# Edge phase: semaphore waits thinned out, `fall` and `shift` buffered per slot, and the hot-row build split around the value scaling

A Trainium2 kernel in raw Bass, reviewed for correctness before it was run.

## The reference

~~~python
import numpy as np
import jax
import jax.numpy as jnp
def _softmax(x, axis=-1):
    return jax.nn.softmax(x, axis=axis)
def _gelu(x):
    return jax.nn.gelu(x, approximate=True)
def _silu(x):
    return jax.nn.silu(x)
def _sigmoid(x):
    return jax.nn.sigmoid(x)
def _layernorm(x, axis=-1, eps=1e-05):
    m = jnp.mean(x, axis=axis, keepdims=True)
    v = jnp.var(x, axis=axis, keepdims=True)
    return (x - m) / jnp.sqrt(v + eps)
def _scatter_add(tgt, idx, src, axis=0):
    return tgt.at[idx].add(src)
def _segment_sum(src, seg, n):
    return jax.ops.segment_sum(src, seg, n)
kernel_name = 'mk_gnn_preln_d2_gnn_r8_94b1e1'
def setup_inputs(seed: int=0):
    np.random.seed(seed)
    _w = jnp.asarray
    def _rec_inputs():
        import jax
        import jax.numpy as jnp
        _gk = jax.random.key(seed)
        x = -0.0003713 + 1 * jax.random.normal(jax.random.fold_in(_gk, 1), (6250, 256), jnp.float32)
        src = jax.random.randint(jax.random.fold_in(_gk, 2), (200000,), 0, 6250, jnp.int32)
        dst = jnp.minimum((6250 * jax.random.uniform(jax.random.fold_in(_gk, 3), (200000,)) ** 2.0).astype(jnp.int32), 49999)
        _o = jnp.argsort(dst, stable=True)
        src = src[_o]
        dst = dst[_o]
        return (x, src, dst)
    x, src, dst = _rec_inputs()
    def _L0_gnn_setup():
        import jax, jax.numpy as jnp
        import numpy as np
        N, F, H, D = (6250, 256, 4, 64)
        E = 100000
        LN_EPS = 1e-05
        def _layernorm(x, g, b):
            mu = jnp.mean(x, axis=-1, keepdims=True)
            var = jnp.mean(jnp.square(x - mu), axis=-1, keepdims=True)
            return (x - mu) * jax.lax.rsqrt(var + LN_EPS) * g + b
        key = jax.random.key(seed)
        ks = jax.random.split(key, 12)
        s = 1.0 / np.sqrt(F)
        return {'feat': jax.random.normal(ks[0], (N, F), dtype=jnp.float32), 'src': jax.random.randint(ks[1], (E,), 0, N, dtype=jnp.int32), 'dst': jax.random.randint(ks[2], (E,), 0, N, dtype=jnp.int32), 'Wq': jax.random.uniform(ks[3], (F, H * D), jnp.float32, -s, s), 'Wk': jax.random.uniform(ks[4], (F, H * D), jnp.float32, -s, s), 'Wv': jax.random.uniform(ks[5], (F, H * D), jnp.float32, -s, s), 'ln_g': jnp.ones((F,), jnp.float32), 'ln_b': jnp.zeros((F,), jnp.float32), 'W1': jax.random.uniform(ks[6], (F, 4 * F), jnp.float32, -s, s), 'b1': jnp.zeros((4 * F,), jnp.float32), 'alpha': jnp.full((4 * F,), 0.25, jnp.float32), 'W2': jax.random.uniform(ks[7], (4 * F, F), jnp.float32, -s / 2.0, s / 2.0), 'b2': jnp.zeros((F,), jnp.float32)}
    _L0_gnn_all = _L0_gnn_setup()
    _L0_gnn_in = {k: v for k, v in _L0_gnn_all.items() if k in ('Wq', 'Wk', 'Wv', 'ln_g', 'ln_b', 'W1', 'b1', 'alpha', 'W2', 'b2')}
    del _L0_gnn_all
    def _L1_gnn_setup():
        import jax, jax.numpy as jnp
        import numpy as np
        N, IN_CH, HEADS, OUT_CH, E = (6250, 256, 4, 64, 100000)
        key = jax.random.key(seed)
        k1, k2, k3, k4, k5 = jax.random.split(key, 5)
        x = jax.random.normal(k1, (N, IN_CH), dtype=jnp.float32)
        edge_index = jax.random.randint(k2, (2, E), 0, N, dtype=jnp.int64)
        bw = float(np.sqrt(6.0 / (IN_CH + HEADS * OUT_CH)))
        ba = float(np.sqrt(6.0 / (HEADS + OUT_CH)))
        weight = jax.random.uniform(k3, (IN_CH, HEADS * OUT_CH), jnp.float32, -bw, bw)
        attn_l = jax.random.uniform(k4, (HEADS, OUT_CH), jnp.float32, -ba, ba)
        attn_r = jax.random.uniform(k5, (HEADS, OUT_CH), jnp.float32, -ba, ba)
        return {'x': x, 'edge_index': edge_index, 'weight': weight, 'attn_l': attn_l, 'attn_r': attn_r}
    _L1_gnn_all = _L1_gnn_setup()
    _L1_gnn_in = {k: v for k, v in _L1_gnn_all.items() if k in ('weight', 'attn_l', 'attn_r')}
    del _L1_gnn_all
    return {'x': x, 'src': src, 'dst': dst, 'L0_gnn_Wq': _L0_gnn_in['Wq'], 'L0_gnn_Wk': _L0_gnn_in['Wk'], 'L0_gnn_Wv': _L0_gnn_in['Wv'], 'L0_gnn_ln_g': _L0_gnn_in['ln_g'], 'L0_gnn_ln_b': _L0_gnn_in['ln_b'], 'L0_gnn_W1': _L0_gnn_in['W1'], 'L0_gnn_b1': _L0_gnn_in['b1'], 'L0_gnn_alpha': _L0_gnn_in['alpha'], 'L0_gnn_W2': _L0_gnn_in['W2'], 'L0_gnn_b2': _L0_gnn_in['b2'], 'L1_gnn_weight': _L1_gnn_in['weight'], 'L1_gnn_attn_l': _L1_gnn_in['attn_l'], 'L1_gnn_attn_r': _L1_gnn_in['attn_r']}
def reference(x, src, dst, L0_gnn_Wq, L0_gnn_Wk, L0_gnn_Wv, L0_gnn_ln_g, L0_gnn_ln_b, L0_gnn_W1, L0_gnn_b1, L0_gnn_alpha, L0_gnn_W2, L0_gnn_b2, L1_gnn_weight, L1_gnn_attn_l, L1_gnn_attn_r):
    import jax
    import jax.numpy as jnp
    def _L0_gnn_ref(feat, src, dst, Wq, Wk, Wv, ln_g, ln_b, W1, b1, alpha, W2, b2):
        import jax, jax.numpy as jnp
        import numpy as np
        N, F, H, D = (6250, 256, 4, 64)
        E = 100000
        LN_EPS = 1e-05
        def _layernorm(x, g, b):
            mu = jnp.mean(x, axis=-1, keepdims=True)
            var = jnp.mean(jnp.square(x - mu), axis=-1, keepdims=True)
            return (x - mu) * jax.lax.rsqrt(var + LN_EPS) * g + b
        feat_c = jax.lax.stop_gradient(feat)
        q = (feat @ Wq).reshape(N, H, D)
        k = (feat_c @ Wk).reshape(N, H, D)
        v = (feat_c @ Wv).reshape(N, H, D)
        e = jnp.einsum('ehd,ehd->eh', k[src], q[dst]) / jnp.sqrt(jnp.float32(H * D))
        emax = jax.ops.segment_max(e, dst, num_segments=N)
        ex = jnp.exp(e - emax[dst])
        denom = jax.ops.segment_sum(ex, dst, num_segments=N)
        a = ex / denom[dst]
        m = v[src] * a[..., None]
        ft2 = jax.ops.segment_sum(m, dst, num_segments=N).reshape(N, F)
        rst = ft2 + feat
        rst = _layernorm(rst, ln_g, ln_b)
        h = rst @ W1 + b1
        h = jnp.where(h > 0, h, alpha * h)
        ffn = h @ W2 + b2
        rst = _layernorm(rst + ffn, ln_g, ln_b)
        return rst
    def _L1_gnn_ref(x, edge_index, weight, attn_l, attn_r):
        import jax, jax.numpy as jnp
        import numpy as np
        N, IN_CH, HEADS, OUT_CH, E = (6250, 256, 4, 64, 100000)
        heads, out_ch = attn_l.shape
        n = x.shape[0]
        xt = jnp.matmul(x, weight).reshape(-1, heads, out_ch)
        row, col = (edge_index[0], edge_index[1])
        alpha_l = jnp.einsum('ehd,hd->eh', xt[row], attn_l)
        alpha_r = jnp.einsum('ehd,hd->eh', xt[col], attn_r)
        alpha = jax.nn.softmax(jax.nn.leaky_relu(alpha_l + alpha_r, 0.01), axis=1)
        tmp = jnp.einsum('nh,nhd->nd', alpha[:n], xt[col[:n]])
        out = jnp.broadcast_to(tmp[:, None, :], (n, heads, out_ch))
        return out.reshape(n, heads * out_ch)
    edge_index = jnp.stack([src, dst])
    h = jnp.maximum(_layernorm(x, axis=-1), 0.0)
    x = x + _L0_gnn_ref(h, src, dst, L0_gnn_Wq, L0_gnn_Wk, L0_gnn_Wv, L0_gnn_ln_g, L0_gnn_ln_b, L0_gnn_W1, L0_gnn_b1, L0_gnn_alpha, L0_gnn_W2, L0_gnn_b2)
    h = jnp.maximum(_layernorm(x, axis=-1), 0.0)
    x = x + _L1_gnn_ref(h, edge_index, L1_gnn_weight, L1_gnn_attn_l, L1_gnn_attn_r)
    return x
_drawn_inputs = setup_inputs
def setup_inputs(seed=0):
    import zlib
    import numpy as np
    out = dict(_drawn_inputs(seed))
    spreads = {'L0_gnn_ln_g': (1.0, 0.2),
     'L0_gnn_ln_b': (0.0, 0.1),
     'L0_gnn_b1': (0.0, 0.382),
     'L0_gnn_alpha': (0.25, 0.6),
     'L0_gnn_b2': (0.0, 0.1)}
    factors = {'L0_gnn_Wq': 8.0, 'L0_gnn_Wk': 8.0}
    for name, (base, spread) in spreads.items():
        noise = np.random.default_rng([zlib.crc32(name.encode()), seed]).standard_normal(out[name].shape)
        drawn = base * np.exp(spread * noise) if base else spread * noise
        out[name] = jnp.asarray(drawn.astype(out[name].dtype))
    for name, factor in factors.items():
        out[name] = (out[name] * factor).astype(out[name].dtype)
    return out
~~~

## The kernel before

This version passed the check below.

Parts that the change does not touch are left out, as marked.

~~~python
import concourse.bass as bass
from concourse import mybir
from contextlib import ExitStack
fp32 = mybir.dt.float32
i32 = mybir.dt.int32
i16 = mybir.dt.int16
ALU = mybir.AluOpType
ACT = mybir.ActivationFunctionType
AX = mybir.AxisListType.X
P = 128
N, F = 6250, 256
H, D = 4, 64
HID = 4 * F
E = 200000
NT = -(-N // P)
TAIL = N - (NT - 1) * P
NTE = NT + 1
G = 4
EG = G * P
NG = -(-E // EG)
NROW = NG * G
NCH = -(-NROW // P)
NS = NG + NT - 1
W = D + 1
U = 4
BIG = 2.0 ** 100
PAD_DST = 8191
EPS = 1e-5
SCALE = 1.0 / 16.0
# ... lines 30 to 43 left out
def wait(eng, sem, value):
    if isinstance(value, int) and value <= 0:
        return
    eng.wait_ge(sem, value)
def bcast(ap, axis, n):
    shape = list(ap.shape)
    shape[axis] = n
    return ap.broadcast_to(shape)
def gnn_kernel(nc, x, src, dst, Wq, Wk, Wv, ln_g, ln_b, W1, b1, alpha, W2, b2, weight, attn_l, attn_r, out):
    kv_tab = nc.dram_tensor("kv_tab", (NT * P, 2 * F), fp32, kind="Internal").ap()
    h_tab = nc.dram_tensor("h_tab", (NT * P, F), fp32, kind="Internal").ap()
    xt_tab = nc.dram_tensor("xt_tab", (NT * P, F + H), fp32, kind="Internal").ap()
    al_tab = nc.dram_tensor("al_tab", (NT * P, H), fp32, kind="Internal").ap()
    dst_pad = nc.dram_tensor("dst_pad", (NROW * P,), i16, kind="Internal").ap()
    flag_tab = nc.dram_tensor("flag_tab", (NROW, P), fp32, kind="Internal").ap()
    meta_tab = nc.dram_tensor("meta_tab", (P, NG * 3 * G), fp32, kind="Internal").ap()
    T = Names()
# ... lines 61 to 64 left out
    T.kv_tab, T.h_tab, T.xt_tab, T.al_tab = kv_tab, h_tab, xt_tab, al_tab
    T.dst_pad, T.flag_tab, T.meta_tab = dst_pad, flag_tab, meta_tab
    with ExitStack() as ctx:
        T.arena = ctx.enter_context(nc.sbuf_tensor("arena", [P, 52600], fp32))
        T.psum = ctx.enter_context(nc.psum_tensor("psum", [P, 8, 512], fp32))
# ... lines 70 to 93 left out
def schedule_phase(nc, T):
# ... lines 95 to 120 left out
    with ExitStack() as ctx:
        def sem(name):
            return ctx.enter_context(nc.semaphore(name))
# ... lines 124 to 129 left out
        def _(sp):
            sp.wait_ge(pads_set, 2)
            for lst, tile in ((T.dst, dst_i), (T.src, src_i)):
                sp.dma_start(tile[:, 0:NCH - 1, :], lst[0:(NCH - 1) * P * P].rearrange("(c p f) -> p c f", p=P, f=P)).then_inc(edges_in, 16)
                sp.dma_start(tile[0:full_last, NCH - 1, :], lst[(NCH - 1) * P * P:full * P].rearrange("(p f) -> p f", f=P)).then_inc(edges_in, 16)
                sp.dma_start(tile[full_last:full_last + 1, NCH - 1, 0:rest], lst[full * P:E].unsqueeze(0)).then_inc(edges_in, 16)
            sp.wait_ge(shorts_set, 1)
            sp.dma_start(T.dst_pad[0:(NCH - 1) * P * P].rearrange("(c p f) -> p c f", p=P, f=P), dst_s[:, 0:NCH - 1, :]).then_inc(padded_out, 16)
            sp.dma_start(T.dst_pad[(NCH - 1) * P * P:NROW * P].rearrange("(p f) -> p f", f=P), dst_s[0:rows_last, NCH - 1, :]).then_inc(padded_out, 16)
            sp.wait_ge(flags_set, 1)
            sp.dma_start(T.flag_tab[0:(NCH - 1) * P, :].rearrange("(c p) f -> p c f", p=P), start[:, 0:NCH - 1, :]).then_inc(flags_out, 16)
            sp.dma_start(T.flag_tab[(NCH - 1) * P:NROW, :], start[0:rows_last, NCH - 1, :]).then_inc(flags_out, 16)
            sp.wait_ge(meta_built, 3 * NCH)
            sp.dma_start(T.meta_tab[:, :], meta[:, 0:NG, :].rearrange("p a b -> p (a b)")).then_inc(meta_out, 16)
            sp.wait_ge(meta_out, 16)
            sp.dma_start(last[:, :, :].rearrange("p a b -> p (a b)"), T.meta_tab[P - 1:P, :].broadcast_to([NT - 1, NG * 3 * G])).then_inc(last_in, 16)
            sp.wait_ge(padded_out, 32)
            sp.wait_ge(flags_out, 32)
# ... lines 148 to 154 left out
        def _(v):
# ... lines 156 to 166 left out
            nc.vector.tensor_scalar(c.ident[:, :], iota_row, part[:, 0:1], None, ALU.is_equal).then_inc(consts, 1)
            link(nc.vector.tensor_scalar(limit[:, :], part[:, :], 1.0, float(P), ALU.add, ALU.mult))
            v.wait_ge(edges_in, 6 * 16)
            nc.vector.tensor_copy(dst_s[:, :, :], dst_i[:, :, :]).then_inc(shorts_set, 1)
# ... lines 171 to 182 left out
            link(nc.vector.tensor_scalar(less[:, :], last[:, :, 2 * G - 1], limit[0:NT - 1, 0:1], None, ALU.is_lt))
            link(nc.vector.tensor_reduce(turn[0:NT - 1, :], less[:, :], AX, ALU.add))
            link(nc.vector.tensor_scalar(turn[0:NT - 1, :], turn[0:NT - 1, :], part[0:NT - 1, 0:1], 1.0, ALU.add, ALU.add))
            nc.vector.tensor_scalar(reach[:, :], c.iota[0:NT - 1, 0:NS], turn[0:NT - 1, 0:1], None, ALU.is_ge).then_inc(reached, 1)
            v.wait_ge(nt_counted, 1)
# ... lines 188 to 192 left out
            link(nc.vector.tensor_scalar(part[:, :], part[:, :], -1.0, None, ALU.mult))
            link(nc.vector.tensor_scalar(c.win_nodes[:, :], nt_f[:, :], -float(P), part[:, 0:1], ALU.mult, ALU.add))
            link(nc.vector.tensor_copy(c.nt_row[0:1, 0:NS], nt_f[0:1, :]))
            link(nc.vector.tensor_tensor(ea_f[:, :], c.iota[0:1, 0:NS], nt_f[0:1, :], ALU.subtract))
            link(nc.vector.tensor_copy(c.ea_row[0:1, 0:NS], ea_f[:, :]))
        @block.tensor
# ... lines 199 to 209 left out
def feature_phase(nc, T):
# ... lines 211 to 224 left out
    X = c.acc[:, 0:NT * F].rearrange("p (t f) -> p t f", f=F)
    ps = T.psum
    LOADS = 4
    PER = (NT - 1) // LOADS
    with ExitStack() as ctx:
        def sem(name):
            return ctx.enter_context(nc.semaphore(name))
# ... lines 232 to 246 left out
        def has(t):
            return not isinstance(t, int) or t < NT
        @block.sync
        def _(sp):
# ... lines 251 to 257 left out
            def store_h(t, b):
                sp.wait_ge(h_ready, t + 1)
                sp.dma_start(T.h_tab[bass.ds(t * P, P), :], hs[:, b, :]).then_inc(h_out[b], 16)
            store_h(0, 0)
            store_h(1, 1)
            def body(t, b, turn):
                if has(t + 2):
                    store_h(t + 2, b)
                sp.wait_ge(kv_ready, t + 1)
                rows = T.kv_tab[bass.ds(t * P, P), :]
                sp.dma_start(rows, kv[:, b, :]).then_inc(kv_out[b], 16)
            tiles(sp, body)
# ... lines 270 to 273 left out
        def _(v):
# ... lines 275 to 280 left out
            for k in range(LOADS):
                v.wait_ge(x_in[k], 16)
                with v.Fori(k * PER, (k + 1) * PER) as t:
                    nc.vector.bn_stats(stats[:, bass.ds(t, 1), :].rearrange("p a b -> p (a b)"),
                                       X[:, bass.ds(t, 1), :].rearrange("p a b -> p (a b)")).then_inc(normed, 1)
            v.wait_ge(x_in[LOADS], 16)
            nc.vector.bn_stats(stats[:, NT - 1, :], X[:, NT - 1, :]).then_inc(normed, 1)
            v.wait_ge(normed, NT)
            me, mo, se, so = (stats[:, :, j] for j in (1, 4, 2, 5))
            link(nc.vector.tensor_tensor(mean[:, :], me, mo, ALU.add))
            link(nc.vector.tensor_scalar(mean[:, :], mean[:, :], 0.5, None, ALU.mult))
            link(nc.vector.tensor_tensor(half[:, :], me, mean[:, :], ALU.subtract))
            link(nc.vector.tensor_tensor(half[:, :], half[:, :], half[:, :], ALU.mult))
            link(nc.vector.tensor_tensor(var[:, :], se, so, ALU.add))
            link(nc.vector.scalar_tensor_tensor(var[:, :], var[:, :], 1.0 / F, half[:, :], ALU.mult, ALU.add))
            nc.vector.tensor_scalar(var[:, :], var[:, :], EPS, None, ALU.add).then_inc(var_ready, 1)
            v.wait_ge(std_ready, 1)
            link(nc.vector.reciprocal(rstd[:, :], std[:, :]))
# ... lines 299 to 315 left out
        def _(act):
# ... lines 317 to 319 left out
            def make_h(t, b, turn):
                wait(act, hT_ps, t - 1)
                wait(act, h_out[b], 16 * turn)
                nc.scalar.activation(hs[:, b, :], X[:, bass.ds(t, 1), :].rearrange("p a b -> p (a b)"), ACT.Relu,
                                     bias=nmr[:, bass.ds(t, 1)], scale=rstd[:, bass.ds(t, 1)]).then_inc(h_ready, 1)
            make_h(0, 0, 0)
            make_h(1, 1, 0)
            def body(t, b, turn):
                if has(t + 2):
                    make_h(t + 2, b, turn + 1)
                act.wait_ge(q_ps, t + 1)
                nc.scalar.activation(c.q[:, bass.ds(t, 1), :].rearrange("p a b -> p (a b)"), ps[:, 2 + b, 0:F],
                                     ACT.Copy, scale=SCALE).then_inc(q_ready, 1)
            tiles(act, body)
# ... lines 334 to 357 left out
def edge_phase(nc, T):
    c = T.c
    at = c.base + NTE * F
    def take(shape, dt=fp32):
        nonlocal at
        size = 1
        for n in shape[1:]:
            size *= n
        at += size
        return carve(T.arena, at - size, shape, dt)
    kv = take([P, U, G * 2 * F]).rearrange("p u (g f) -> p u g f", g=G)
    nodes = carve(T.arena, at, [P, U, EG // 2]).rearrange("p u f -> p (u f)").bitcast(i16).rearrange("p (u f) -> p u f", u=U)
    at += U * EG // 2
    hot_w = take([P, U, EG])
    hot_e = take([P, U, EG]).rearrange("p u (g w) -> p u g w", g=G)
    meta = take([P, U, 3 * G])
    flags = take([16, U, P])
    prod = take([P, G, F])
    pv = take([P, U, G * H * W]).rearrange("p u (g h w) -> p u g h w", g=G, h=H)
    score = take([P, 2, G * H])
    runmax = take([16, P])
    ends = take([P, G, H + 1])
    absent = take([P, G])
    local = take([P, G])
    grpmax = take([P, G, H])
    topmax = take([P, H])
    newmax = take([P, 2, H])
    fall = take([P, H])
    shift = take([P, G * H])
    decay = take([P, U, H])
    assert at <= 52600, at
    ps = T.psum
    qe = [ps[:, 2 * b:2 * b + 2, :].rearrange("p b (g f) -> p (b g) f", f=F) for b in range(2)]
    sums = [ps[:, 4 + b, 0:H * W] for b in range(2)]
    scoreT = ps[0:16, 6, 0:P]
    endsT = ps[:, 6, P:P + 16]
    grp = ps[:, 7, 0:G * (H + 1)].rearrange("p (g k) -> p g k", g=G)
    ref = ps[:, 7, 64:64 + G * H]
    acc = c.acc.rearrange("p (t h w) -> p t h w", h=H, w=W)
    LAST = NS + 4
    with ExitStack() as ctx:
        def sem(name):
            return ctx.enter_context(nc.semaphore(name))
        meta_in = [sem(f"meta_in{u}") for u in range(U)]
        rows_in = [sem(f"rows_in{u}") for u in range(U)]
        kv_in = [sem(f"kv_in{u}") for u in range(U)]
        hot_w_ready, hot_e_ready, ends_ready, prod_ready = sem("hot_w_ready"), sem("hot_e_ready"), sem("ends_ready"), sem("prod_ready")
        max_link, max_ready, score_ready, shift_ready = sem("max_link"), sem("max_ready"), sem("score_ready"), sem("shift_ready")
        distance_ready = sem("distance_ready")
        local_ready = sem("local_ready")
        gather_begins, turn_begins = sem("gather_begins"), sem("turn_begins")
        scan_ready, added = sem("scan_ready"), sem("added")
        qe_ready, grp_ready, ref_ready, scoreT_ready, endsT_ready, sums_ready = (
            sem(n) for n in ("qe_ready", "grp_ready", "ref_ready", "scoreT_ready", "endsT_ready", "sums_ready"))
        p_ready, decay_ready, pv_ready, top_set = sem("p_ready"), sem("decay_ready"), sem("pv_ready"), sem("top_set")
        block = ctx.enter_context(nc.Block())
        def loop(eng, total, body, before=None):
            whole = total // U
            for i in range(2 * U):
                body(i, i % U, i // U, before(eng, i) if before and i == 0 else None)
            with eng.Fori(2, whole - 2) as k:
                for u in range(U):
                    body(U * k + u, u, k, before(eng, U * k) if before and u == 0 else None)
            for i in range((whole - 2) * U, total):
                body(i, i % U, i // U, None)
        def load(eng, row, s):
            return eng.value_load(row[0:1, bass.ds(s, 1)] if not isinstance(s, int) else row[0:1, s:s + 1],
                                  min_val=0, max_val=NG - 1 if row is c.ea_row else NT - 1)
        @block.sync
        def _(sp):
            def body(s, u, turn, _):
                ea = load(sp, c.ea_row, s)
                wait(sp, ends_ready, s - U + 1)
                sp.dma_start(meta[:, u, :], T.meta_tab[:, bass.ds(ea * (3 * G), 3 * G)]).then_inc(meta_in[u], 16)
                wait(sp, hot_w_ready, s - U + 1)
                sp.dma_start(nodes[:, u, :], T.dst_pad[bass.ds(ea * EG, EG)].partition_broadcast(P)).then_inc(rows_in[u], 16)
                wait(sp, scan_ready, s - U + 1)
                for g in range(1):
                    fl = T.flag_tab[bass.ds(ea * G, G), :].unsqueeze(1).broadcast_to([G, H, P])
                    sp.dma_start(flags[:, u, :], fl).then_inc(rows_in[u], 16)
            loop(sp, NS, body)
        @block.gpsimd
        def _(pool):
            def body(s, u, turn, _):
                pool.wait_ge(meta_in[u], 16 * (turn + 1))
                wait(pool, pv_ready, s - U + 1)
                pool.sem_inc(gather_begins, 1)
                for g in range(G):
                    pool.indirect_dma_start(out=kv[:, u, g, :], out_offset=None, in_=T.kv_tab[:, :],
                                            in_offset=bass.IndirectOffsetOnAxis(ap=meta[:, u, g:g + 1].bitcast(i32), axis=0),
                                            ).then_inc(kv_in[u], 16)
            loop(pool, NS, body)
        @block.vector
        def _(v):
            links = 4
            nc.vector.memset(newmax[:, :, :], -BIG).then_inc(top_set, 1)
            def body(i, u, turn, _):
                one = isinstance(i, int)
                u1, t1 = (u - 1) % U, turn - (1 if u < 1 else 0)
                if not one or 1 <= i <= NS:
                    v.wait_ge(endsT_ready, i)
                    wait(v, grp_ready, i - 1)
                    nc.vector.tensor_tensor(ends[:, :, 0:H], endsT.rearrange("p (g h) -> p g h", g=G),
                                            bcast(meta[:, u1, 2 * G:3 * G].unsqueeze(2), 2, H), ALU.mult)
                    nc.vector.tensor_scalar(ends[:, :, H:H + 1], meta[:, u1, 2 * G:3 * G].unsqueeze(2), BIG, None, ALU.mult).then_inc(ends_ready, 1)
                if not one or i < NS:
                    v.wait_ge(qe_ready, i + 1)
                    v.wait_ge(kv_in[u], 64 * (turn + 1))
                    wait(v, score_ready, i)
                    nc.vector.tensor_tensor(prod[:, :, :], kv[:, u, :, 0:F], qe[u % 2], ALU.mult).then_inc(prod_ready, 1)
                window = load(v, c.nt_row, i - 4) if not one or i >= 4 else None
                fresh, flush = not one or 1 <= i <= NS, not one or i >= 4
                if flush:
                    v.wait_ge(sums_ready, i - 3)
                    v.wait_ge(decay_ready, i - 3)
                    wait(v, added, i - 4)
                def add_head(h):
                    if flush:
                        a = acc[:, bass.ds(window, 1), h, :].rearrange("p a w -> p (a w)")
                        m = nc.vector.scalar_tensor_tensor(a, a, decay[:, u, h:h + 1], sums[u % 2][:, h * W:(h + 1) * W], ALU.mult, ALU.add)
                        if h == H - 1:
                            m.then_inc(added, 1)
                if fresh:
                    v.wait_ge(grp_ready, i)
                    n0 = links * (i - 1)
                    nc.vector.tensor_scalar(absent[:, :], grp[:, :, H], BIG, None, ALU.subtract).then_inc(max_link, 1)
                add_head(0)
                if fresh:
                    v.wait_ge(max_link, n0 + 1)
                    nc.vector.tensor_tensor(grpmax[:, :, :], grp[:, :, 0:H], bcast(absent[:, :].unsqueeze(2), 2, H), ALU.add).then_inc(max_link, 1)
                add_head(1)
                if fresh:
                    v.wait_ge(max_link, n0 + 2)
                    nc.vector.tensor_reduce(topmax[:, :], grpmax[:, :, :].rearrange("p g h -> p h g"), AX, ALU.max).then_inc(max_link, 1)
                add_head(2)
                if fresh:
                    v.wait_ge(max_link, n0 + 3)
                    wait(v, ref_ready, i - 2)
                    now, before = newmax[:, (u + 1) % 2, :], newmax[:, u % 2, :]
                    new = c.win_new[:, bass.ds(i - 1, 1)]
                    nc.vector.scalar_tensor_tensor(now, before, new, topmax[:, :], ALU.add, ALU.max).then_inc(max_link, 1)
                add_head(3)
                if fresh:
                    v.wait_ge(max_link, n0 + 4)
                    wait(v, decay_ready, i - 1)
                    nc.vector.scalar_tensor_tensor(fall[:, :], before, new, now, ALU.add, ALU.subtract).then_inc(max_ready, 1)
                if not one or i < NS:
                    v.wait_ge(prod_ready, i + 1)
                    nc.vector.tensor_reduce(score[:, u % 2, :], prod[:, :, :].rearrange("p g (h d) -> p (g h) d", h=H), AX, ALU.add).then_inc(score_ready, 1)
                if not one or 1 <= i <= NS:
                    v.wait_ge(ref_ready, i)
                    wait(v, p_ready, i - 1)
                    nc.vector.tensor_tensor(shift[:, :], score[:, (u + 1) % 2, :], ref, ALU.subtract).then_inc(shift_ready, 1)
                if not one or i < NS:
                    nc.vector.tensor_scalar(local[:, :], meta[:, u, G:2 * G], c.win_base[:, bass.ds(i, 1)], None, ALU.subtract).then_inc(local_ready, 1)
                    v.wait_ge(scoreT_ready, i + 1)
                    wait(v, endsT_ready, i)
                    nc.vector.tensor_tensor_scan(runmax[:, :], flags[:, u, :], scoreT, -BIG, ALU.add, ALU.max).then_inc(scan_ready, 1)
                    wait(v, sums_ready, i - U + 1)
                    v.wait_ge(local_ready, i + 1)
                    nc.vector.tensor_tensor(hot_e[:, u, :, :], bcast(c.iota[:, 0:P].unsqueeze(1), 1, G),
                                            bcast(local[:, :].unsqueeze(2), 2, P), ALU.is_equal).then_inc(hot_e_ready, 1)
            v.wait_ge(top_set, 1)
            loop(v, LAST, body)
        @block.scalar
        def _(act):
            def build_hot_w(s, u, turn):
                act.wait_ge(rows_in[u], 32 * (turn + 1))
                wait(act, ref_ready, s - U + 1)
                nc.scalar.activation(hot_w[:, u, :], nodes[:, u, :], ACT.Square, bias=c.win_nodes[:, bass.ds(s, 1)]).then_inc(distance_ready, 1)
                act.wait_ge(distance_ready, s + 1)
                nc.scalar.activation(hot_w[:, u, :], hot_w[:, u, :], ACT.Relu, bias=1.0, scale=-1.0).then_inc(hot_w_ready, 1)
            for s in range(U):
                build_hot_w(s, s, 0)
            def body(s, u, turn, _):
                act.wait_ge(shift_ready, s + 1)
                wait(act, sums_ready, s - U + 1)
                nc.scalar.activation(pv[:, u, :, :, D:W].rearrange("p g h w -> p (g h w)"), shift[:, :], ACT.Exp).then_inc(p_ready, 1)
                act.wait_ge(max_ready, s + 1)
                wait(act, added, s - U + 1)
                nc.scalar.activation(decay[:, u, :], fall[:, :], ACT.Exp).then_inc(decay_ready, 1)
                act.wait_ge(p_ready, s + 1)
                for g in range(G):
                    for h in range(H):
                        m = nc.scalar.activation(pv[:, u, g, h, 0:D], kv[:, u, g, F + h * D:F + (h + 1) * D], ACT.Copy,
                                                 scale=pv[:, u, g, h, D:W])
                m.then_inc(pv_ready, 1)
                if not isinstance(s, int) or s + U < NS:
                    build_hot_w(s + U, u, turn + 1)
            loop(act, NS, body)
        @block.tensor
        def _(pe):
            nts = {}
            def queries(s, u, window):
                pe.wait_ge(hot_w_ready, s + 1)
                wait(pe, prod_ready, s - 1)
                qw = c.q[:, bass.ds(window, 1), :].rearrange("p a f -> p (a f)")
                for g in range(G):
                    m = nc.tensor.matmul(qe[u % 2][:, g, :], hot_w[:, u, g * P:(g + 1) * P], qw, start=True, stop=True)
                m.then_inc(qe_ready, 1)
            def body(i, u, turn, _):
                one = isinstance(i, int)
                u1, u3 = (u - 1) % U, (u - 3) % U
                if one and i == 0:
                    queries(0, 0, load(pe, c.nt_row, 0))
                if not one or 1 <= i <= NS:
                    pe.wait_ge(ends_ready, i)
                    pe.wait_ge(hot_e_ready, i)
                    wait(pe, max_ready, i - 1)
                    for g in range(G):
                        m = nc.tensor.matmul(grp[:, g, :], hot_e[:, u1, g, :], ends[:, g, :], start=True, stop=True)
                    m.then_inc(grp_ready, 1)
                if not one or i + 1 < NS:
                    queries(i + 1, (u + 1) % U, load(pe, c.nt_row, i + 1))
                if not one or 1 <= i <= NS:
                    pe.wait_ge(max_ready, i)
                    wait(pe, shift_ready, i - 1)
                    for g in range(G):
                        m = nc.tensor.matmul(ref[:, g * H:(g + 1) * H], hot_w[:, u1, g * P:(g + 1) * P], newmax[:, (u + 1) % 2, :], start=True, stop=True)
                    m.then_inc(ref_ready, 1)
                if not one or i < NS:
                    pe.wait_ge(score_ready, i + 1)
                    wait(pe, scan_ready, i)
                    nc.tensor.transpose(scoreT, score[:, u % 2, :], c.ident[:, :]).then_inc(scoreT_ready, 1)
                def sum_tiles(tiles):
                    for g in tiles:
                        m = nc.tensor.matmul(sums[(u + 1) % 2], hot_e[:, u3, g, :], pv[:, u3, g, :, :].rearrange("p h w -> p (h w)"),
                                             start=(g == 0), stop=(g == G - 1))
                        if g == G - 1:
                            m.then_inc(sums_ready, 1)
                due = not one or 3 <= i < NS + 3
                if due:
                    pe.wait_ge(pv_ready, i - 2)
                    wait(pe, added, i - 4)
                    sum_tiles(range(0, G // 2))
                if not one or i < NS:
                    pe.wait_ge(scan_ready, i + 1)
                    wait(pe, ends_ready, i)
                    pe.sem_inc(turn_begins, 1)
                    nc.tensor.transpose(endsT, runmax[:, :], c.ident[0:16, 0:16]).then_inc(endsT_ready, 1)
                if due:
                    sum_tiles(range(G // 2, G))
            loop(pe, LAST, body)
def node_phase(nc, T):
    c = T.c
    at = c.base
    def take(shape, dt=fp32):
        nonlocal at
        size = 1
        for n in shape[1:]:
            size *= n
        at += size
        return carve(T.arena, at - size, shape, dt)
    KF, KH = F // P, HID // P
    w1 = take([P, KF, HID])
    w2 = take([P, KH, F])
    wx = take([P, KF, F + 2 * H])
    att = take([P, 2, F])
    attw = take([P, F])
    gain, shift, b2 = take([P, F]), take([P, F]), take([P, F])
    b1, slope = take([P, KH]), take([P, KH])
    c.edge_src = take([P, NT], i32)
# ... lines 620 to 642 left out
    def tile_of(view, t):
        return view[:, bass.ds(t, 1), :].rearrange("p a f -> p (a f)")
    with ExitStack() as ctx:
        def sem(name):
            return ctx.enter_context(nc.semaphore(name))
# ... lines 648 to 668 left out
        def window(j, back):
            return not isinstance(j, int) or back <= j < NT + back
        @block.sync
        def _(sp):
            for tile, src in ((w1, T.W1.rearrange("(k p) n -> p k n", p=P)), (w2, T.W2.rearrange("(k p) n -> p k n", p=P)),
                              (wx[:, :, 0:F], T.weight.rearrange("(k p) n -> p k n", p=P)),
                              (att[:, 0, :], T.attn_r.rearrange("h d -> (h d)").partition_broadcast(P)),
                              (att[:, 1, :], T.attn_l.rearrange("h d -> (h d)").partition_broadcast(P)),
                              (gain, T.ln_g.partition_broadcast(P)), (shift, T.ln_b.partition_broadcast(P)), (b2, T.b2.partition_broadcast(P)),
                              (b1, T.b1.rearrange("(k p) -> p k", p=P)), (slope, T.alpha.rearrange("(k p) -> p k", p=P))):
                sp.dma_start(tile, src, allow_slow_non_contiguous=True).then_inc(w_in, 16)
            def load_h(t, b):
                sp.dma_start(hin[:, b, :], T.h_tab[bass.ds(t * P, P), :]).then_inc(h_in[b], 16)
            def load_x(t, b):
                if isinstance(t, int) and t == NT - 1:
                    sp.dma_start(xin[0:TAIL, b, :], T.x[t * P:N, :]).then_inc(x_in[b], 16)
                else:
                    sp.dma_start(xin[:, b, :], T.x[bass.ds(t * P, P), :]).then_inc(x_in[b], 16)
            load_h(0, 0)
            load_h(1, 1)
# ... lines 689 to 701 left out
            def store(t, b):
                sp.dma_start(T.xt_tab[bass.ds(t * P, P), :], xt[:, b, 0:F + H]).then_inc(xt_out[b], 16)
                sp.dma_start(T.al_tab[bass.ds(t * P, P), :], xt[:, b, F + H:F + 2 * H]).then_inc(xt_out[b], 16)
            loop(sp, body)
            sp.wait_ge(idx_in, 32)
# ... lines 707 to 709 left out
        def _(v):
# ... lines 711 to 722 left out
            for k in range(KF):
                for d in range(2):
                    link(nc.vector.tensor_tensor(attw, wx[:, k, 0:F], att[:, d, :], ALU.mult))
                    link(nc.vector.tensor_reduce(wx[:, k, F + d * H:F + (d + 1) * H], attw.rearrange("p (h d) -> p h d", h=H), AX, ALU.add))
            def average(st, mv, st_sem, var_sem, t):
                v.wait_ge(st_sem, t + 1)
# ... lines 729 to 733 left out
            def body(j, b, turn):
                a, hidden, c2, d1 = window(j, 0), window(j, 1), window(j, 3), window(j, 4)
                ra, yc = r[:, b, :], y[:, 1 - b, :]
                if a:
                    wait(v, rst_ready, j - 1)
                    nc.vector.tensor_tensor(ra.rearrange("p (h d) -> p h d", h=H),
                                            acc4[:, bass.ds(j, 1), :, 0:D].rearrange("p a h d -> p (a h) d"),
                                            bcast(rden[:, bass.ds(j, 1), :].rearrange("p a h -> p (a h)").unsqueeze(2), 2, D),
                                            ALU.mult).then_inc(scaled, 1)
                if c2:
                    v.wait_ge(rb_ready, j - 2)
                    v.wait_ge(ffn_mm, j - 2)
                    wait(v, x2_ready, j - 4)
                    nc.vector.tensor_tensor(yc, ffn_ps, tile_of(accF[:, :, 0:F], j - 3), ALU.add).then_inc(y_ready, 1)
                if a:
                    v.wait_ge(scaled, j + 1)
                    v.wait_ge(h_in[b], 16 * (turn + 1))
                    nc.vector.tensor_tensor(ra, ra, hin[:, b, :], ALU.add).then_inc(summed, 1)
                if c2:
                    v.wait_ge(y_ready, j - 2)
# ... lines 754 to 772 left out
                if c2:
                    v.wait_ge(inv_C, j - 2)
                    nc.vector.tensor_scalar(yc, yc, mvC[:, 0:1], sdC[:, 0:1], ALU.subtract, ALU.mult).then_inc(y_normed, 1)
                if a:
                    v.wait_ge(inv_A, j + 1)
                    nc.vector.tensor_scalar(ra, ra, mvA[:, 0:1], sdA[:, 0:1], ALU.subtract, ALU.mult).then_inc(r_normed, 1)
                if d1:
                    invert(sdD, std_D, inv_D, j - 4)
                    v.wait_ge(inv_D, j - 3)
                    wait(v, h2T_mm, j - 4)
                    nc.vector.tensor_scalar(z, x2, mvD[:, 0:1], sdD[:, 0:1], ALU.subtract, ALU.mult).then_inc(z_ready, 1)
                if hidden:
                    wait(v, ffn_mm, j - 2)
                    for k in range(KH):
                        v.wait_ge(halves, KH * (j - 1) + k + 1)
                        nc.vector.scalar_tensor_tensor(hid[:, 1 - b, k, :], below[:, k, :], slope[:, k:k + 1], above[:, k, :],
                                                       ALU.mult, ALU.add).then_inc(hid_ready, 1)
            loop(v, body)
        @block.gpsimd
        def _(pool):
            pool.wait_ge(w_in, 16 * 10)
            def body(j, b, turn):
# ... lines 795 to 802 left out
                if c2:
                    pool.wait_ge(y_gain, j - 2)
                    nc.gpsimd.tensor_tensor(yc, yc, shift, ALU.add).then_inc(y_shift, 1)
                if a:
                    pool.wait_ge(rst_gain, j + 1)
                    wait(pool, rstT_mm, j - 1)
                    nc.gpsimd.tensor_tensor(ro, ra, shift, ALU.add).then_inc(rst_ready, 1)
                if c2:
                    pool.wait_ge(y_shift, j - 2)
                    pool.wait_ge(x_in[1 - b], 16 * (turn - 1 + b))
                    nc.gpsimd.tensor_tensor(tile_of(accF[:, :, 0:F], j - 3), yc, xin[:, 1 - b, :], ALU.add).then_inc(x2_ready, 1)
                if a:
                    pool.wait_ge(rst_ready, j + 1)
                    nc.gpsimd.tensor_tensor(tile_of(accF[:, :, 0:F], j), ro, b2, ALU.add).then_inc(rb_ready, 1)
            loop(pool, body)
        @block.scalar
        def _(act):
# ... lines 820 to 829 left out
            def body(j, b, turn):
# ... lines 831 to 850 left out
                if window(j, 4):
                    act.wait_ge(xt_mm, j - 3)
                    if not isinstance(j, int) or j >= 6:
                        wait(act, xt_out[b], 32 * (turn - 2))
                    nc.scalar.copy(xt[:, b, :], xt_ps).then_inc(xt_ready, 1)
# ... lines 856 to 894 left out
def output_phase(nc, T):
# ... lines 896 to 904 left out
    PER, LINKS = 7, 10
    PARTS = NT // PER
    with ExitStack() as ctx:
        def sem(name):
            return ctx.enter_context(nc.semaphore(name))
        rows_in = [sem(f"rows_in{k}") for k in range(PARTS)]
        link_sem, shifted, powered, part_ready, stored = sem("link"), sem("shifted"), sem("powered"), sem("part_ready"), sem("stored")
        block = ctx.enter_context(nc.Block())
        @block.gpsimd
        def _(pool):
            for t in range(NT):
                for tab, tile, ids in ((T.al_tab, al[:, t, :], c.edge_src), (T.xt_tab, xg[:, t, :], c.edge_dst)):
                    pool.indirect_dma_start(out=tile, out_offset=None, in_=tab[:, :],
                                            in_offset=bass.IndirectOffsetOnAxis(ap=ids[:, t:t + 1], axis=0)).then_inc(rows_in[t // PER], 16)
        @block.vector
        def _(v):
# ... lines 921 to 925 left out
            for k in range(PARTS):
                ts = slice(k * PER, (k + 1) * PER)
                s, m = sc[:, ts, :], mx[:, ts]
                v.wait_ge(rows_in[k], 32 * PER)
                link(nc.vector.tensor_tensor(s, al[:, ts, :], xg[:, ts, F:F + H], ALU.add))
                link(nc.vector.scalar_tensor_tensor(s, s, 0.01, s, ALU.mult, ALU.max))
                link(nc.vector.tensor_reduce(m, s, AX, ALU.max))
                nc.vector.tensor_tensor(s, s, bcast(m.unsqueeze(2), 2, H), ALU.subtract).then_inc(shifted, 1)
                v.wait_ge(powered, k + 1)
                link(nc.vector.tensor_reduce(m, s, AX, ALU.add))
                link(nc.vector.reciprocal(m, m))
                link(nc.vector.tensor_tensor(s, s, bcast(m.unsqueeze(2), 2, H), ALU.mult))
                heads = xg[:, ts, 0:F].rearrange("p t (h d) -> p t h d", h=H)
                link(nc.vector.tensor_tensor(heads, heads, bcast(s.unsqueeze(3), 3, D), ALU.mult))
                link(nc.vector.tensor_tensor(heads[:, :, 0:2, :], heads[:, :, 0:2, :], heads[:, :, 2:4, :], ALU.add))
                link(nc.vector.tensor_tensor(mixed[:, ts, :], heads[:, :, 0, :], heads[:, :, 1, :], ALU.add))
                o = accF[:, ts, 0:F].rearrange("p t (h d) -> p t h d", h=H)
                nc.vector.tensor_tensor(o, o, bcast(mixed[:, ts, :].unsqueeze(2), 2, H), ALU.add).then_inc(part_ready, 1)
        @block.scalar
        def _(act):
            for k in range(PARTS):
                s = sc[:, k * PER:(k + 1) * PER, :]
                act.wait_ge(shifted, k + 1)
                nc.scalar.activation(s, s, ACT.Exp).then_inc(powered, 1)
        @block.sync
        def _(sp):
# ... lines 952 to 957 left out
_INS = ['x', 'src', 'dst', 'L0_gnn_Wq', 'L0_gnn_Wk', 'L0_gnn_Wv', 'L0_gnn_ln_g', 'L0_gnn_ln_b', 'L0_gnn_W1', 'L0_gnn_b1',
        'L0_gnn_alpha', 'L0_gnn_W2', 'L0_gnn_b2', 'L1_gnn_weight', 'L1_gnn_attn_l', 'L1_gnn_attn_r']
def kernel(**inputs):
# ... lines 961 to 966 left out
    for name in _INS:
        a = _np.ascontiguousarray(inputs[name])
        arrays[f"in_{name}"] = a
        args.append(nc.dram_tensor(f"in_{name}", a.shape, _mybir.dt.from_np(a.dtype), kind="ExternalInput").ap())
    args.append(nc.dram_tensor("out_0", (N, F), fp32, kind="ExternalOutput").ap())
# ... lines 972 to 975 left out
~~~

## The change

The edge loop carries many waits that repeat what an engine already knows through another semaphore. The change drops those waits and `decay_ready`. It gives `fall` and `shift` U slots, so that the Vector engine need not wait for ScalarE's exponentials. It also issues the Square half of the hot-row build in the middle of the scaling activations, so that its result is ready when the Relu half runs.

~~~diff
--- before.py
+++ after.py
@@ -381,10 +381,10 @@
     local = take([P, G])
     grpmax = take([P, G, H])
     topmax = take([P, H])
     newmax = take([P, 2, H])
-    fall = take([P, H])
-    shift = take([P, G * H])
+    fall = take([P, U, H])
+    shift = take([P, U, G * H])
     decay = take([P, U, H])
     assert at <= 52600, at
     ps = T.psum
     qe = [ps[:, 2 * b:2 * b + 2, :].rearrange("p b (g f) -> p (b g) f", f=F) for b in range(2)]
@@ -430,12 +430,9 @@
                 wait(sp, ends_ready, s - U + 1)
                 sp.dma_start(meta[:, u, :], T.meta_tab[:, bass.ds(ea * (3 * G), 3 * G)]).then_inc(meta_in[u], 16)
                 wait(sp, hot_w_ready, s - U + 1)
                 sp.dma_start(nodes[:, u, :], T.dst_pad[bass.ds(ea * EG, EG)].partition_broadcast(P)).then_inc(rows_in[u], 16)
-                wait(sp, scan_ready, s - U + 1)
-                for g in range(1):
-                    fl = T.flag_tab[bass.ds(ea * G, G), :].unsqueeze(1).broadcast_to([G, H, P])
-                    sp.dma_start(flags[:, u, :], fl).then_inc(rows_in[u], 16)
+                sp.dma_start(flags[:, u, :], T.flag_tab[bass.ds(ea * G, G), :].unsqueeze(1).broadcast_to([G, H, P])).then_inc(rows_in[u], 16)
             loop(sp, NS, body)
         @block.gpsimd
         def _(pool):
             def body(s, u, turn, _):
@@ -455,23 +452,19 @@
                 one = isinstance(i, int)
                 u1, t1 = (u - 1) % U, turn - (1 if u < 1 else 0)
                 if not one or 1 <= i <= NS:
                     v.wait_ge(endsT_ready, i)
-                    wait(v, grp_ready, i - 1)
                     nc.vector.tensor_tensor(ends[:, :, 0:H], endsT.rearrange("p (g h) -> p g h", g=G),
                                             bcast(meta[:, u1, 2 * G:3 * G].unsqueeze(2), 2, H), ALU.mult)
                     nc.vector.tensor_scalar(ends[:, :, H:H + 1], meta[:, u1, 2 * G:3 * G].unsqueeze(2), BIG, None, ALU.mult).then_inc(ends_ready, 1)
                 if not one or i < NS:
                     v.wait_ge(qe_ready, i + 1)
                     v.wait_ge(kv_in[u], 64 * (turn + 1))
-                    wait(v, score_ready, i)
                     nc.vector.tensor_tensor(prod[:, :, :], kv[:, u, :, 0:F], qe[u % 2], ALU.mult).then_inc(prod_ready, 1)
                 window = load(v, c.nt_row, i - 4) if not one or i >= 4 else None
                 fresh, flush = not one or 1 <= i <= NS, not one or i >= 4
                 if flush:
                     v.wait_ge(sums_ready, i - 3)
-                    v.wait_ge(decay_ready, i - 3)
-                    wait(v, added, i - 4)
                 def add_head(h):
                     if flush:
                         a = acc[:, bass.ds(window, 1), h, :].rearrange("p a w -> p (a w)")
                         m = nc.vector.scalar_tensor_tensor(a, a, decay[:, u, h:h + 1], sums[u % 2][:, h * W:(h + 1) * W], ALU.mult, ALU.add)
@@ -491,67 +484,62 @@
                     nc.vector.tensor_reduce(topmax[:, :], grpmax[:, :, :].rearrange("p g h -> p h g"), AX, ALU.max).then_inc(max_link, 1)
                 add_head(2)
                 if fresh:
                     v.wait_ge(max_link, n0 + 3)
-                    wait(v, ref_ready, i - 2)
                     now, before = newmax[:, (u + 1) % 2, :], newmax[:, u % 2, :]
                     new = c.win_new[:, bass.ds(i - 1, 1)]
                     nc.vector.scalar_tensor_tensor(now, before, new, topmax[:, :], ALU.add, ALU.max).then_inc(max_link, 1)
                 add_head(3)
                 if fresh:
                     v.wait_ge(max_link, n0 + 4)
-                    wait(v, decay_ready, i - 1)
-                    nc.vector.scalar_tensor_tensor(fall[:, :], before, new, now, ALU.add, ALU.subtract).then_inc(max_ready, 1)
+                    nc.vector.scalar_tensor_tensor(fall[:, u1, :], before, new, now, ALU.add, ALU.subtract).then_inc(max_ready, 1)
                 if not one or i < NS:
                     v.wait_ge(prod_ready, i + 1)
                     nc.vector.tensor_reduce(score[:, u % 2, :], prod[:, :, :].rearrange("p g (h d) -> p (g h) d", h=H), AX, ALU.add).then_inc(score_ready, 1)
                 if not one or 1 <= i <= NS:
                     v.wait_ge(ref_ready, i)
-                    wait(v, p_ready, i - 1)
-                    nc.vector.tensor_tensor(shift[:, :], score[:, (u + 1) % 2, :], ref, ALU.subtract).then_inc(shift_ready, 1)
+                    nc.vector.tensor_tensor(shift[:, u1, :], score[:, (u + 1) % 2, :], ref, ALU.subtract).then_inc(shift_ready, 1)
                 if not one or i < NS:
                     nc.vector.tensor_scalar(local[:, :], meta[:, u, G:2 * G], c.win_base[:, bass.ds(i, 1)], None, ALU.subtract).then_inc(local_ready, 1)
                     v.wait_ge(scoreT_ready, i + 1)
-                    wait(v, endsT_ready, i)
                     nc.vector.tensor_tensor_scan(runmax[:, :], flags[:, u, :], scoreT, -BIG, ALU.add, ALU.max).then_inc(scan_ready, 1)
-                    wait(v, sums_ready, i - U + 1)
                     v.wait_ge(local_ready, i + 1)
                     nc.vector.tensor_tensor(hot_e[:, u, :, :], bcast(c.iota[:, 0:P].unsqueeze(1), 1, G),
                                             bcast(local[:, :].unsqueeze(2), 2, P), ALU.is_equal).then_inc(hot_e_ready, 1)
             v.wait_ge(top_set, 1)
             loop(v, LAST, body)
         @block.scalar
         def _(act):
-            def build_hot_w(s, u, turn):
+            def distance(s, u, turn):
                 act.wait_ge(rows_in[u], 32 * (turn + 1))
-                wait(act, ref_ready, s - U + 1)
                 nc.scalar.activation(hot_w[:, u, :], nodes[:, u, :], ACT.Square, bias=c.win_nodes[:, bass.ds(s, 1)]).then_inc(distance_ready, 1)
+            def build_hot_w(s, u):
                 act.wait_ge(distance_ready, s + 1)
                 nc.scalar.activation(hot_w[:, u, :], hot_w[:, u, :], ACT.Relu, bias=1.0, scale=-1.0).then_inc(hot_w_ready, 1)
             for s in range(U):
-                build_hot_w(s, s, 0)
+                distance(s, s, 0)
+                build_hot_w(s, s)
             def body(s, u, turn, _):
                 act.wait_ge(shift_ready, s + 1)
-                wait(act, sums_ready, s - U + 1)
-                nc.scalar.activation(pv[:, u, :, :, D:W].rearrange("p g h w -> p (g h w)"), shift[:, :], ACT.Exp).then_inc(p_ready, 1)
-                act.wait_ge(max_ready, s + 1)
-                wait(act, added, s - U + 1)
-                nc.scalar.activation(decay[:, u, :], fall[:, :], ACT.Exp).then_inc(decay_ready, 1)
+                nc.scalar.activation(pv[:, u, :, :, D:W].rearrange("p g h w -> p (g h w)"), shift[:, u, :], ACT.Exp).then_inc(p_ready, 1)
+                nc.scalar.activation(decay[:, u, :], fall[:, u, :], ACT.Exp)
+                more = not isinstance(s, int) or s + U < NS
                 act.wait_ge(p_ready, s + 1)
                 for g in range(G):
+                    if more and g == G // 2:
+                        distance(s + U, u, turn + 1)
                     for h in range(H):
                         m = nc.scalar.activation(pv[:, u, g, h, 0:D], kv[:, u, g, F + h * D:F + (h + 1) * D], ACT.Copy,
                                                  scale=pv[:, u, g, h, D:W])
                 m.then_inc(pv_ready, 1)
-                if not isinstance(s, int) or s + U < NS:
-                    build_hot_w(s + U, u, turn + 1)
+                if more:
+                    build_hot_w(s + U, u)
             loop(act, NS, body)
         @block.tensor
         def _(pe):
             nts = {}
             def queries(s, u, window):
                 pe.wait_ge(hot_w_ready, s + 1)
-                wait(pe, prod_ready, s - 1)
                 qw = c.q[:, bass.ds(window, 1), :].rearrange("p a f -> p (a f)")
                 for g in range(G):
                     m = nc.tensor.matmul(qe[u % 2][:, g, :], hot_w[:, u, g * P:(g + 1) * P], qw, start=True, stop=True)
                 m.then_inc(qe_ready, 1)
@@ -561,24 +549,20 @@
                 if one and i == 0:
                     queries(0, 0, load(pe, c.nt_row, 0))
                 if not one or 1 <= i <= NS:
                     pe.wait_ge(ends_ready, i)
-                    pe.wait_ge(hot_e_ready, i)
-                    wait(pe, max_ready, i - 1)
                     for g in range(G):
                         m = nc.tensor.matmul(grp[:, g, :], hot_e[:, u1, g, :], ends[:, g, :], start=True, stop=True)
                     m.then_inc(grp_ready, 1)
                 if not one or i + 1 < NS:
                     queries(i + 1, (u + 1) % U, load(pe, c.nt_row, i + 1))
                 if not one or 1 <= i <= NS:
                     pe.wait_ge(max_ready, i)
-                    wait(pe, shift_ready, i - 1)
                     for g in range(G):
                         m = nc.tensor.matmul(ref[:, g * H:(g + 1) * H], hot_w[:, u1, g * P:(g + 1) * P], newmax[:, (u + 1) % 2, :], start=True, stop=True)
                     m.then_inc(ref_ready, 1)
                 if not one or i < NS:
                     pe.wait_ge(score_ready, i + 1)
-                    wait(pe, scan_ready, i)
                     nc.tensor.transpose(scoreT, score[:, u % 2, :], c.ident[:, :]).then_inc(scoreT_ready, 1)
                 def sum_tiles(tiles):
                     for g in tiles:
                         m = nc.tensor.matmul(sums[(u + 1) % 2], hot_e[:, u3, g, :], pv[:, u3, g, :, :].rearrange("p h w -> p (h w)"),
@@ -587,13 +571,11 @@
                             m.then_inc(sums_ready, 1)
                 due = not one or 3 <= i < NS + 3
                 if due:
                     pe.wait_ge(pv_ready, i - 2)
-                    wait(pe, added, i - 4)
                     sum_tiles(range(0, G // 2))
                 if not one or i < NS:
                     pe.wait_ge(scan_ready, i + 1)
-                    wait(pe, ends_ready, i)
                     pe.sem_inc(turn_begins, 1)
                     nc.tensor.transpose(endsT, runmax[:, :], c.ident[0:16, 0:16]).then_inc(endsT_ready, 1)
                 if due:
                     sum_tiles(range(G // 2, G))
~~~

## The check

The check is the build for the chip, then a run in the instruction-level simulator with its race detector on. The run must end, and the outputs must be finite and agree with the reference within bounds. The ways it can end:

A. it passes
B. a data race: two accesses to the same memory (SBUF, PSUM or DRAM) that nothing orders, a PSUM bank conflict among them
C. a semaphore race: a wait that different increments can meet, or an increment or clear that is not ordered with a wait and can change what the wait sees
D. deadlock or hang: instructions wait on each other for ever, whether the build finds the cycle, the simulator stops, or the run times out
E. NaN or inf turns up in an output or on the way
F. wrong values: finite, but they differ from the reference by more than the check allows
G. a read of memory that was never written or still holds another tile's data, or an access out of bounds
H. the build refuses the kernel: no space, an operand or instruction that the hardware rules do not allow, or a check of the builder such as low-precision accumulation
I. the chip stops the program with an error

## The review, before the run

Each dropped wait must follow from a wait that remains. NG = 391 and NT = 49, so NS = 439 and LAST = 443. Steps 0..438 are flushed by Vector trips 4..442.

**Checked and implied on every trip**
- `ends`: the write at trip i follows `grp_ready` ≥ i-1, which trip i-1 waited for.
- `prod`: overwriting it needs score(i-1) finished. `scoreT_ready` ≥ i at trip i-1 gives that, since PE's transpose waits on `score_ready`.
- `hot_e` into grp: `ends_ready` i comes from an instruction after hot_e(i-1) on the same engine.
- `hot_e` reuse: the flush wait `sums_ready, i - 3` covers step i-4.
- `runmax`: `endsT_ready, i` opens the trip.
- `newmax`: `ref_ready` ≥ i-1 was awaited at trip i-1.
- `fall` and `shift` slot u1: the last reader is ScalarE step i-5. `sums_ready` i-3 implies `pv_ready` i-3, which is later on ScalarE.
- `decay` read: `sums_ready` → `pv_ready` → the decay Exp, earlier in ScalarE order. No wait on `decay_ready` remains in the edge phase.
- `decay` and `pv` overwrite: `shift_ready` s+1 comes from Vector trip s+1, after its flush and its `sums_ready` wait.
- `hot_w` overwrite by `distance(s + U)`: `shift_ready` s+1 implies `ref_ready` s+1, and queries(s) precede that on PE.
- `flags` DMA: the `ends_ready, s - U + 1` wait above it is later on Vector than scan(s-U). The read is covered by `rows_in` → `hot_w_ready` → `qe_ready`.
- `qe`, `grp`, `ref`, `scoreT` and `endsT` banks: `ends_ready`, `score_ready`, `max_ready` and `scan_ready` from the same Vector trip cover them.

**Counts, cycles and space**
- `rows_in` still gets 32 per turn. The next pair is issued only after `hot_w_ready`, which follows the previous wait. `distance_ready` advances once per step.
- The earlier `distance` needs the DMAs of s+U. These need `ends_ready` s+1 and `hot_w_ready` s+1, both already reached, so no cycle forms.
- The arena grows by 60 fp32 words per partition. The assert guards it, and the visible sizes suggest room.

**Least trusted place: the drain after the last fresh trip**

Two dropped waits on `added` were implied through `max_ready` and `ref_ready`. Those are produced only while `1 <= i <= NS`, whereas flushes and sums run beyond NS.

*PSUM `sums`.* PE trip 441 is `due` (441 < 442). It writes step 438 into `sums[(u + 1) % 2]` with u = 1, which is `sums[0]`. The previous contents, step 436, are read by Vector trip 440 (u = 0) in the four `add_head` calls. The old `wait(pe, added, i - 4)` asked for 437, exactly trip 440's increment.

What remains is `pe.wait_ge(pv_ready, i - 2)`, that is 439. It comes from ScalarE body 438, which waited only for `shift_ready` 439 from Vector trip 439. PE's last `max_ready` wait, 439, also comes from trip 439. Nothing from trip 440 reaches PE, so the matmul write and the Vector read of one bank are unordered. ScalarE's pace probably separates them in time, but no semaphore does. The Trainium skill's PSUM page says such an overlap must be guarded by semaphore per bank.

*SBUF `acc`.* Each flush reads and rewrites `acc[window]`. In steady state, `fall` follows `add_head(3)`, and its `max_ready` returns to Vector through `ref_ready`. Trips 440, 441 and 442 are not fresh, so that round trip is absent.

`sums_ready` 438 and 439 say nothing about Vector's own preceding writes. The last window expects about 1,700 edges, about four groups, so steps 436..438 very likely share window 48 and form a read-after-write chain. The Trainium skill's VectorE page says program order alone does not make such a chain safe. The kernel's own `max_link` waits follow that rule.

Values in the simulated order are probably right and finite, so an ordering report should come first.

Chances: A 0.12, B 0.81, C 0.02, D 0.01, E 0.01, F 0.01, G 0.01, H 0.01, I 0.00.

Forecast: B.

## The result

The version failed with a data race.

~~~text
PsumBankConflict: PSUM bank conflict (core 0): PE WRITE(psum) and the earlier DVE READ(psum) both use PSUM bank 4, partitions 0-31, and nothing orders them: the earlier instruction is DVE instruction #7679 and engine PE is only synchronized with DVE instructions through #7675. Two engines may not access one 2048-byte PSUM bank within the same 32-partition quadrant at the same time, reads included and whether or not their bytes overlap (here partitions 0-127 on DVE and 0-127 on PE): the bank is one single-ported RAM per partition and the hardware does not arbitrate. On trn2 the NEFF runs to completion and NRT reports TRAINIUM_NC_ERROR_TYPE_PSUM_COLLISION (NRT_EXEC_COMPLETED_WITH_ERR, code 1004), a colliding read can return corrupted data and a colliding Activation or DVE write is mostly dropped; measured for every pairing of a PE write, an Activation read or write and a DVE read or write in one block, clean across quadrants and across banks. Order the two with a semaphore wait, or put them on different banks. (neuron-cc's scheduler fences such pairs, in a pass concourse does not run; Tile serializes the accesses to each PSUM bank.)
Prior Instruction I-3025 : DVE TensorScalarPtr out=[dt.float32@arena_set:R[DVE_tmp_3023][[52600, 128], [1, 65]]] in=[dt.float32@arena_set:R[DVE_tmp_3023][[52600, 128], [1, 65]], dt.float32@arena_set+47992:[[52600, 128], [1, 1]], dt.float32@psum_set+2243:[[4096, 128], [1, 65]]] op0=AluOpType.mult reverse0=False op1=AluOpType.add reverse1=False apply_transpose=False is_tensor_scalar_addr=False is_scalar_tensor_tensor=True is_tensor_tensor_scan=False negate_second_output=False  update:S[added]++1
Current Instruction I-4552 :  PE Matmult wait:S[pv_ready]>=439 out=[dt.float32@psum_set+2048:[[4096, 128], [1, 260]]] in=[dt.float32@arena_set+45613:[[52600, 128], [1, 260]], dt.float32@arena_set+40925:[[52600, 128], [1, 128]]] start_tensor_calc=True stop_tensor_calc=False tile_size=(128, 128) tile_position=(0, 0) 
~~~

## The repair

A later version passed the same check. Against the failing version:

~~~diff
--- before.py
+++ after.py
@@ -458,18 +458,20 @@
                     nc.vector.tensor_scalar(ends[:, :, H:H + 1], meta[:, u1, 2 * G:3 * G].unsqueeze(2), BIG, None, ALU.mult).then_inc(ends_ready, 1)
                 if not one or i < NS:
                     v.wait_ge(qe_ready, i + 1)
                     v.wait_ge(kv_in[u], 64 * (turn + 1))
                     nc.vector.tensor_tensor(prod[:, :, :], kv[:, u, :, 0:F], qe[u % 2], ALU.mult).then_inc(prod_ready, 1)
                 window = load(v, c.nt_row, i - 4) if not one or i >= 4 else None
                 fresh, flush = not one or 1 <= i <= NS, not one or i >= 4
                 if flush:
                     v.wait_ge(sums_ready, i - 3)
+                    if one and i > NS:
+                        v.wait_ge(added, i - 4)
                 def add_head(h):
                     if flush:
                         a = acc[:, bass.ds(window, 1), h, :].rearrange("p a w -> p (a w)")
                         m = nc.vector.scalar_tensor_tensor(a, a, decay[:, u, h:h + 1], sums[u % 2][:, h * W:(h + 1) * W], ALU.mult, ALU.add)
                         if h == H - 1:
                             m.then_inc(added, 1)
                 if fresh:
                     v.wait_ge(grp_ready, i)
                     n0 = links * (i - 1)
@@ -566,18 +568,20 @@
                 def sum_tiles(tiles):
                     for g in tiles:
                         m = nc.tensor.matmul(sums[(u + 1) % 2], hot_e[:, u3, g, :], pv[:, u3, g, :, :].rearrange("p h w -> p (h w)"),
                                              start=(g == 0), stop=(g == G - 1))
                         if g == G - 1:
                             m.then_inc(sums_ready, 1)
                 due = not one or 3 <= i < NS + 3
                 if due:
                     pe.wait_ge(pv_ready, i - 2)
+                    if one and i > NS:
+                        pe.wait_ge(added, i - 4)
                     sum_tiles(range(0, G // 2))
                 if not one or i < NS:
                     pe.wait_ge(scan_ready, i + 1)
                     pe.sem_inc(turn_begins, 1)
                     nc.tensor.transpose(endsT, runmax[:, :], c.ident[0:16, 0:16]).then_inc(endsT_ready, 1)
                 if due:
                     sum_tiles(range(G // 2, G))
             loop(pe, LAST, body)
 def node_phase(nc, T):
~~~

## Which parts matter

Each of these was run through the same check:

- only the part of the repair at lines 467 to 467 (from `def add_head(h):`) of the failing version: failed with a data race, as before
- only the part of the repair at lines 575 to 575 (from `sum_tiles(range(0, G // 2))`) of the failing version: failed with a data race ("RaceCondition: Single-core race (core 0) / READ(arena) without proper synchronization with prior op WRITE(arena) which is DVE instruction #7676, but this READ is only synchronized with DVE instructions through #7674. / Prior Instruction I-3004 : DVE TensorScalarPtr out=[dt.float32@arena_set:R[DVE_tmp_3002][[52600, 128], [1, 65]]] in=[dt.float32@arena_set:R[DVE_tmp_3002][[52600, 128], [1, 65]], dt.float32@arena_set+47989:[[52600, 128], [1, 1]], dt.float32@psum_set+2048:[[4096, 128], [1, 65]]] op0=AluOpType.mult reverse0=False op1=AluOpType.add reverse1=Fa")

## Why

The fault is two dropped waits, both `added, i - 4`: PE's before `sum_tiles`, and Vector's in the flush. They were redundant while a trip is fresh, meaning `1 <= i <= NS`, and for trip 440 after that; from trip 441 on nothing replaces them.

**Sizes.** NG = 391 and NT = 49, so NS = 439 and LAST = 443. The loop's unrolled tail starts at 432, so the last trips have integer `i`.

**Why it held before the drain.** PE waits `max_ready, i` while `1 <= i <= NS`. That increment sits on the `fall` instruction, after `add_head(3)`. At trip i, PE therefore knows that Vector has flushed trip i as well, and may overwrite the bank last read at trip i-1. The last such wait is at trip 439.

**The message, counted out.**
- PE waits `pv_ready` ≥ 439, and i - 2 = 439 gives i = 441 and u = 1.
- `sums[(u + 1) % 2]` is `sums[0]`, bank 4, offset 2048. The instruction has `start_tensor_calc=True`, so it is tile g = 0 of step 438.
- The earlier DVE instruction reads psum+2243 = 2048 + 3·65, which is head 3 of `sums[0]`. Working from the printed `pv` operand through the `take` sizes, `decay` starts at 47989, so 47992 is slot 0, head 3. That is trip 440, flushing step 436.
- Trip 440 is not fresh, so its instructions are the window load and the four heads. Heads at #7676 to #7679 put #7675 at the last instruction of trip 439, the `shift` subtraction, assuming the window load is not numbered.
- `shift_ready` 439 leads to ScalarE body 438, then `pv_ready` 439, then PE. PE's knowledge of Vector stops there.

The dropped PE wait would have asked for 437. `added` gains one per flush from trip 4, so 437 is trip 440's increment.

**The second race.** Vector's flushes read and rewrite `acc[window]`. With only PE's wait restored, the detector reports a READ of arena unordered with head 0's write, #7676, synchronized only through #7674. By the same count #7674 is `fall` of trip 439. The reading instruction is not printed. Head 0 of trip 441 fits: its `sums_ready, 438` comes from PE trip 440, which has learned nothing past `max_ready` 439.

**The repair.** Each engine waits on `added, i - 4` when `one and i > NS`. PE's line orders the overwrite of the bank at trip 441. Vector's line orders the chain on `acc`. Both restore real ordering and do not merely quiet the tool. The part runs show that neither line suffices alone: Vector's alone fails as before, and PE's alone exposes the `acc` race.

By counting, the waits at trip 440 on both engines repeat what `max_ready` and `ref_ready` 439 already give. PE is not due at 442. The waits that carry weight are PE at 441 and Vector at 441 and 442; a repair cut to those is not run.

The other removed waits, the extra slots for `fall` and `shift`, the `flags` DMA and the split `distance`/`build_hot_w` stay as they are in the passing version.

**Not settled.** No run shows whether the outputs would have been right.

## On a chip

The bank conflict would do harm wherever the two accesses overlap in time: by the Trainium skill's PSUM page the hardware does not arbitrate, the run ends with status 1004, and colliding reads return wrong data; whether PE ever arrives early enough here is not shown. For the `acc` chain, the code puts heads 1 to 3 between head 0's write and its next read, and the VectorE page measured one intervening Vector instruction to remove the stale read, so harm from that part is less likely.

## The review in hindsight

The forecast was right. The deciding step was asking how far the substitute for each dropped wait extends: "Those are produced only while `1 <= i <= NS`, whereas flushes and sums run beyond NS." From there the review worked out PE trip 441, step 438, `sums[0]` and the reader in Vector trip 440. The tool named the same pair, down to the `pv_ready` value of 439. The review also named the `acc` chain, which the part run with only PE's wait then exposed.

One argument was right about the missing order but went past what its page measured, which is two consecutive Vector instructions. On `acc` it wrote that the skill's VectorE page "says program order alone does not make such a chain safe". That page also measured that one intervening Vector instruction removes the stale read. In the non-fresh trips three other heads lie between head 0's write and its next read. The missing order was real for the detector, but the harm on a chip was less certain than the sentence suggests.

## What to carry to other kernels

When a wait is removed because another semaphore implies it, write down the trips on which that other semaphore is still produced and awaited. In a software pipeline the drain trips skip the early stages, so an ordering carried by an early stage disappears while the late stages still reuse banks and accumulators. Check the last trips with integers for every engine that reuses a buffer: here the same missing ordering produced one race between PE and Vector and another on Vector's accumulator, and each needed its own wait.
